# A change to a kernel

A Trainium2 kernel in raw Bass. Each change is traced through the code before it is run; then its result is given, and at the end why.

## The inputs

From the reference program:

~~~python
kernel_name = 'mk_seq_postln_d2_jaxref_r8_158de6'
~~~

The reference program's inputs, by name, type and shape:

~~~text
L0_attn_x: float32 [2, 1024, 128]
L0_attn_W_attn: float32 [128, 384]
L0_attn_b_attn: float32 [384]
L0_attn_W_proj: float32 [128, 128]
L0_attn_b_proj: float32 [128]
L0_attn_score_gain: float32 []
L0_ffn_gate_w: float32 [16, 128]
L0_ffn_Wg: float32 [16, 512, 128]
L0_ffn_Wu: float32 [16, 512, 128]
L0_ffn_Wd: float32 [16, 128, 512]
L0_ffn_Sg: float32 [256, 128]
L0_ffn_Su: float32 [256, 128]
L0_ffn_Sd: float32 [128, 256]
L1_attn_W_dq: float32 [128, 32]
L1_attn_W_uq: float32 [32, 128]
L1_attn_W_dkv: float32 [128, 32]
L1_attn_W_uk: float32 [32, 128]
L1_attn_W_uv: float32 [32, 128]
L1_attn_W_o: float32 [128, 128]
L1_ffn_Wg: float32 [128, 8]
L1_ffn_W1: float32 [8, 128, 256]
L1_ffn_W3: float32 [8, 128, 256]
L1_ffn_W2: float32 [8, 256, 128]
~~~

## The kernel

This version passes the check below. Parts that the changes do not touch are left out, as marked.

~~~python
from contextlib import ExitStack
import concourse.bass as bass
from concourse import mybir
F32 = mybir.dt.float32
BF16 = mybir.dt.bfloat16
F16 = mybir.dt.float16
I32 = mybir.dt.int32
U32 = mybir.dt.uint32
ALU = mybir.AluOpType
ACT = mybir.ActivationFunctionType
AX = mybir.AxisListType
P = 128
B = 2
T = 1024
NT = B * T // P
KT = T // P
H = 16
D = P // H
HQ = 4
NQ = B * H // HQ
BANK = 512
REP = 3
ROWS = REP * REP * D
VW = 32
EPS_LN = 1e-5
STEPS = [(0,)] + [(kt, KT - kt) for kt in range(1, KT // 2)] + [(KT // 2,)]
NS = len(STEPS)
def pieces(s):
    out, at = [], 0
    for kt in STEPS[s]:
        out.append((kt, at, T - kt * P))
        at += T - kt * P
    return out, at
def cut(lo, hi, edges):
    out, at = [], lo
    while at < hi:
        nxt = min(hi, ((at - edges) // BANK + 1) * BANK + edges)
        out.append((at, nxt))
        at = nxt
    return out
def score_cuts(s):
    return [(kt, a, b, kt * P + a - at) for kt, at, n in pieces(s)[0] for a, b in cut(at, at + n, 0)]
def value_cuts(s):
    return [(kt, at + qa - kt * P, qa, qb) for kt, at, n in pieces(s)[0] for qa, qb in cut(kt * P, T, 0)]
def spread(main, extra):
    out, done = [], 0
    for n, item in enumerate(main):
# ... lines 48 to 65 left out
STEP_AT = [[job[0] for job in JOBS].index(s) for s in range(NS)] + [NJ]
RELU_AT = {(s, n): j for j, (s, kind, n) in enumerate(JOBS) if kind == "c"}
# ... lines 68 to 74 left out
EVAC_AT = RELU_AT[1, ACT_HEAD]
# ... lines 76 to 89 left out
MROWS = ROWS + REP
# ... lines 91 to 108 left out
def ffn_last(e):
    return max(p for p, (x, _) in enumerate(FFN) if x == e)
# ... lines 111 to 113 left out
def build(nc, a, out):
    with ExitStack() as whole:
        def sem(name):
            return whole.enter_context(nc.semaphore(name))
        def dram(name, shape, dt):
            return nc.dram_tensor(name, shape, dt, kind="Internal").ap()
        def sb(name, shape, dt, scope=whole):
            return scope.enter_context(nc.sbuf_tensor(name, shape, dt))
# ... lines 122 to 126 left out
        causal_ps = [whole.enter_context(nc.psum_tensor(f"causal_ps{i}", [P, T], F32)) for i in range(2)]
        tail_ps = whole.enter_context(nc.psum_tensor("tail_ps", [P, T], F32))
        acc_ps = whole.enter_context(nc.psum_tensor("acc_ps", [P, T], F32))
        slots = [*causal_ps, tail_ps]
        banks = [t[:, h * BANK:(h + 1) * BANK] for t in (causal_ps[0], causal_ps[1], tail_ps, acc_ps)
# ... lines 132 to 217 left out
        M = ExitStack()
# ... lines 219 to 224 left out
        S = sb("S", [P, NT, E0], F32, M)
# ... lines 226 to 244 left out
        slot = sb("slot", [P, NT * E0], I32, M)
# ... lines 246 to 271 left out
        N = ExitStack()
        latent = sb("latent", [2 * DC, B * T], F32, N)
        QM = sb("QM", [P, 2, HQ, T], BF16, N)
        KM = sb("KM", [P, 2, HQ, T], BF16, N)
        QE = sb("QE", [P, 2, HQ, T], BF16, N)
        KE = sb("KE", [P, 2, HQ, T], BF16, N)
        EX = sb("EX", [P, 2, HQ, T], F32, N)
# ... lines 279 to 289 left out
        Z_odd = sb("Z_odd", [P, NT, P], F32, N)
        N.close()
        F = ExitStack()
        gate1 = sb("gate1", [P, E1], F32, F)
        GG = sb("GG", [P, NT, E1], F32, F)
        rowF = sb("rowF", [P, 3, NT], F32, F)
        cmp_a = sb("cmp_a", [P, NT, E1, E1], F32, F)
        cmp_b = sb("cmp_b", [P, NT, E1, E1], F32, F)
        lower = sb("lower", [P, E1, E1], F32, F)
        rankF = sb("rankF", [P, NT, E1], F32, F)
        GW = sb("GW", [P, NT, E1], F32, F)
        WT = sb("WT", [P, E1, NT], F32, F)
        w1 = sb("w1", [P, HALF_E, F1], F32, F)
        w3 = sb("w3", [P, HALF_E, F1], F32, F)
        w2 = sb("w2", [P, HALF_E, F1 // P, P], F32, F)
        act_f = sb("act_f", [P, 2, BANK], F32, F)
        hid_f = sb("hid_f", [P, 2, F1 // P, BANK], F32, F)
        F.close()
        ln_var = sem("ln_var")
        ln_std = sem("ln_std")
        ln_rec = sem("ln_rec")
        ln_stat = sem("ln_stat")
        ln_x = sem("ln_x")
        res_in = sem("res_in")
        yt_full = sem("yt_full")
        yt_sb = sem("yt_sb")
        out_full = sem("out_full")
        z_sb = sem("z_sb")
        xt_full = sem("xt_full")
        xt_sb = sem("xt_sb")
        moe_w_in = sem("moe_w_in")
        sh_up = sem("sh_up")
        sh_act = sem("sh_act")
        sh_hid = sem("sh_hid")
        sh_down = sem("sh_down")
        sh_sum = sem("sh_sum")
        sh_out = sem("sh_out")
        logits = sem("logits")
        row_max = sem("row_max")
        exps = sem("exps")
        probs = sem("probs")
        xs_out = sem("xs_out")
        sc_full = sem("sc_full")
        counted = sem("counted")
        totalled = sem("totalled")
        search = sem("search")
        found = sem("found")
        thr_full = sem("thr_full")
        marked = sem("marked")
        ranked = sem("ranked")
        token_hot = sem("token_hot")
        listed = sem("listed")
        list_sb = sem("list_sb")
        idx_full = sem("idx_full")
        idx_sb = sem("idx_sb")
        masks_ready = sem("masks_ready")
        gathered = [sem(f"gathered{k}") for k in range(4)]
        weights = [sem(f"weights{k}") for k in range(4)]
        g_turned = sem("g_turned")
        g_sb = sem("g_sb")
        up_full = sem("up_full")
        gelu_done = sem("gelu_done")
        hid_done = sem("hid_done")
        down_full = sem("down_full")
        out_sb = sem("out_sb")
        scattered = [sem(f"scattered{i}") for i in range(2)]
        zeros_set = sem("zeros_set")
        zeros_out = sem("zeros_out")
        z_summed = sem("z_summed")
        z_in = [sem(f"z_in{n}") for n in range(CH)]
        w2_in = sem("w2_in")
        lat_full = sem("lat_full")
        lat_sb = sem("lat_sb")
# ... lines 363 to 368 stand in the diff
        mx_full = sem("mx_full")
        m_sb = sem("m_sb")
        m_chain = sem("m_chain")
        m_out = sem("m_out")
        exp_full = sem("exp_full")
        exp_done = sem("exp_done")
        exp_masked = sem("exp_masked")
        exp_summed = sem("exp_summed")
        e_out = sem("e_out")
        e_turned = sem("e_turned")
        e_normed = sem("e_normed")
        e_chain = sem("e_chain")
        f_gate_in = sem("f_gate_in")
        f_logits = sem("f_logits")
        f_max = sem("f_max")
        f_exp = sem("f_exp")
        f_win = [sem(f"f_win{i}") for i in range(HALF_E)]
        f_up = sem("f_up")
        f_act = sem("f_act")
        f_hid = sem("f_hid")
        f_y = sem("f_y")
        f_acc = sem("f_acc")
        block = whole.enter_context(nc.Block())
        def at_least(eng, s, value):
            if not isinstance(value, int) or value > 0:
                eng.wait_ge(s, value)
        def job_drained(eng, g, j):
            if j < 0:
                g, j = g - 1, j + NJ
            if BY_ACT[j]:
                at_least(eng, drained_act, N_ACT * g + ORDER_OF[j] + 1)
            else:
                at_least(eng, drained_dve, N_DVE * g + ORDER_OF[j] + 1)
        def maxima(par, n, scores, reduce, op, **how):
            hh, c = MAX[n]
            (o0, step, cnt), groups = MAX_JOBS[c]
            w = groups[0][2]
            return reduce(mx[:, par, hh, o0:o0 + step * (cnt - 1) + 1:step],
                          scores[:, 0:cnt * w].rearrange("p (c w) -> p c w", w=w), AX.X, op, **how)
        @block.sync
        def _(sp):
            sp.dma_start(w_attn[:, 0:2 * P], a["w_qk"]).then_inc(w_qk_in, 16)
            sp.dma_start(XT[:, 0:T], a["xT"][:, 0:T]).then_inc(xT_in[0], 16)
            sp.dma_start(b_cols[:, :], a["b_cols"]).then_inc(cols_in, 16)
            sp.dma_start(gain[:, :], a["gain"].broadcast_to([P, 1])).then_inc(cols_in, 16)
            sp.dma_start(w_attn[:, 2 * P:3 * P], a["w_v"]).then_inc(wv_in, 16)
            sp.dma_start(b_v[:, :], a["b_attn"][2 * P:3 * P].unsqueeze(0).broadcast_to([P, P])).then_inc(wv_in, 16)
            sp.dma_start(XT[:, T:2 * T], a["xT"][:, T:2 * T]).then_inc(xT_in[1], 16)
            sp.dma_start(w_proj[:, :], a["w_proj"]).then_inc(w_in, 16)
            sp.dma_start(YT[:, 0, 0:P], a["b_proj"].unsqueeze(0).broadcast_to([P, P])).then_inc(w_in, 16)
            sp.dma_start(X[:, :, :], a["x"].rearrange("(i p) c -> p i c", p=P)).then_inc(x_in, 16)
            def store_parts(layer, b):
                for n in range(REP):
                    for m, parts in enumerate((q_parts, k_parts)):
                        sp.wait_ge(part_done, 2 * REP * (B * layer + b) + 2 * n + m + 1)
                        quads = slice(b * (NQ // B), (b + 1) * (NQ // B))
                        sp.dma_start(parts[quads, :, n].rearrange("k d h t -> (k d) h t"), pt[:, m, n, :]
                                     ).then_inc(part_out[m][n], 16)
            def parts_stored(layer, b):
                for m in range(2):
                    for n in range(REP):
                        sp.wait_ge(part_out[m][n], 16 * (B * layer + b + 1))
            def load_stack(q_stack, k_stack, g, done):
                q, k = [(parts[g] if isinstance(g, int) else
                         parts[bass.ds(g, 1), :, :, :, :].rearrange("o d r h t -> (o d) r h t")).rearrange("d r h t -> d r (h t)")
                        for parts in (q_parts, k_parts)]
                sp.dma_start(q_stack[0:ROWS, :, :].rearrange("p h t -> p (h t)"),
                             q.rearrange("d r x -> (d r) x").unsqueeze(1).broadcast_to([D * REP, REP, HQ * T])
                             ).then_inc(done, 16)
                for n in range(REP):
                    sp.dma_start(k_stack[n:ROWS:REP, :, :].rearrange("p h t -> p (h t)"),
                                 k[:, n:n + 1, :].broadcast_to([D, REP, HQ * T])).then_inc(done, 16)
            def one_of_rows(dram_ap, g):
                return dram_ap[g] if isinstance(g, int) else dram_ap[bass.ds(g, 1), :, :].rearrange("o a b -> (o a) b")
            def load_quad(g, par):
                load_stack(QS[:, par, :, :], KS[:, par, :, :], g, stack_in[par])
            for b in range(B):
                store_parts(0, b)
                parts_stored(0, b)
                load_quad(b, b)
            for j in range(NQ // 2 - 1):
                sp.wait_ge(step_summed, (2 * j + 1) * NS)
                load_quad(2 * j + 2, 0)
                sp.wait_ge(step_summed, (2 * j + 2) * NS)
                load_quad(2 * j + 3, 1)
            sp.wait_ge(zeros_set, 1)
            sp.dma_start(moe_rows[1].rearrange("(i p) d -> p i d", p=P), Z[:, :, :]).then_inc(zeros_out, 16)
            sp.wait_ge(normed, NQ)
            for dst, src in ((gate_t[:, :], a["gate_t"]), (sg_t[:, :], a["sg_t"]), (su_t[:, :], a["su_t"]),
                             (sd_t[:, :, :], a["sd_t"].rearrange("(k p) d -> p k d", p=P))):
                sp.dma_start(dst, src).then_inc(moe_w_in, 16)
            def load_expert(e, k):
                for dst, name in ((wg, "wg_t"), (wu, "wu_t")):
                    sp.dma_start(dst[:, k, :], one_of(a[name], e)).then_inc(weights[k], 16)
                sp.dma_start(wd[:, k, :].rearrange("p (m d) -> p m d", d=P),
                             one_of(a["wd_t"], e).rearrange("(m p) d -> p m d", p=P)).then_inc(weights[k], 16)
            def one_of(ap, e):
                return ap[e] if isinstance(e, int) else ap[bass.ds(e, 1), :, :].rearrange("o a b -> (o a) b")
            for k in range(4):
                load_expert(k, k)
            for dst, src in ((w_down[:, 0:DC], a["w_dq"]), (w_down[:, DC:2 * DC], a["w_dkv"]),
                             (w_up[0:DC, 0, :], a["w_uq"]), (w_up[DC:2 * DC, 0, :], a["w_uk"]),
                             (w_up[DC:2 * DC, 1, :], a["w_uv"]), (w_o[:, :], a["w_o"])):
                sp.dma_start(dst, src).then_inc(w2_in, 16)
            for n in range(CH):
                sp.wait_ge(sh_sum, n + 1)
                sp.dma_start(moe_rows[0][n * BANK:(n + 1) * BANK, :].rearrange("(i p) d -> p i d", p=P),
                             Z[:, n * CT:(n + 1) * CT, :]).then_inc(sh_out, 16)
            sp.wait_ge(probs, 1)
            xs = xs_rows.rearrange("(i p) w -> p i w", p=P)
            sp.dma_start(xs[:, :, 0:P], X[:, :, :]).then_inc(xs_out, 16)
            sp.dma_start(xs[:, :, P:XW], S[:, :, :]).then_inc(xs_out, 16)
            with sp.Fori(0, E0 // 4 - 1) as j:
                for k in range(4):
                    sp.wait_ge(down_full, 4 * j + k + 1)
                    load_expert(4 * j + 4 + k, k)
            for i in range(2):
                sp.wait_ge(scattered[i], 16 * NH * E0 // 2)
            for n in range(CH):
                for z, rows in zip((Z, Z_odd), moe_rows):
                    sp.dma_start(z[:, n * CT:(n + 1) * CT, :],
                                 rows[n * BANK:(n + 1) * BANK, :].rearrange("(i p) d -> p i d", p=P)).then_inc(z_in[n], 16)
            def load_max(g, par):
                load_stack(QM[:, par, :, :], KM[:, par, :, :], g, max_in[par])
            def store_max(g):
                sp.wait_ge(m_sb, g + 1)
                sp.dma_start(one_of_rows(m_rows, g).rearrange("r (h t) -> h r t", t=P), mparts[:, :, :]).then_inc(m_out, 16)
            def load_exp(g, par):
                sp.wait_ge(m_out, 16 * (g + 1))
# ... lines 498 to 503 stand in the diff
                load_max(b, b)
            sp.wait_ge(ones_set, 1)
            for par in range(2):
                sp.wait_ge(first_full, len(MAX) * (par + 1))
                load_max(2 + par, par)
                store_max(par)
                load_exp(par, par)
            for j in range(NQ // 2 - 2):
                for par in range(2):
                    sp.wait_ge(max_full, len(MAX) * (2 * j + 1 + par))
                    load_max(2 * j + 4 + par, par)
                    store_max(2 * j + 2 + par)
                    sp.wait_ge(exp_summed, NS * (2 * j + 1 + par))
                    load_exp(2 * j + 2 + par, par)
            for par in range(2):
                store_max(NQ - 2 + par)
                sp.wait_ge(exp_summed, NS * (NQ - 3 + par))
                load_exp(NQ - 2 + par, par)
            sp.wait_ge(max_full, len(MAX) * (NQ - 2))
            sp.dma_start(gate1[:, :], a["gate1"]).then_inc(f_gate_in, 16)
            def load_ffn(e, k):
                for dst, name in ((w1, "w1"), (w3, "w3")):
                    sp.dma_start(dst[:, k, :], one_of(a[name], e)).then_inc(f_win[k], 16)
                sp.dma_start(w2[:, k, :, :], one_of(a["w2"], e).rearrange("(m p) d -> p m d", p=P)
                             ).then_inc(f_win[k], 16)
            for e in range(E1):
                if e >= HALF_E:
                    sp.wait_ge(f_y, ffn_last(e - HALF_E) + 1)
                load_ffn(e, e % HALF_E)
            for n in range(CH):
                sp.wait_ge(ln_x, 3 * CH + n + 1)
                sp.dma_start(out[n * BANK:(n + 1) * BANK, :].rearrange("(i p) d -> p i d", p=P),
                             X[:, n * CT:(n + 1) * CT, :]).then_inc(finish, 16)
            sp.wait_ge(finish, 16 * CH)
        @block.tensor
        def _(pe):
            pe.wait_ge(w_qk_in, 16)
            for m in range(2 * B):
                b = m // 2
                pe.wait_ge(xT_in[b], 16)
                if m > 1:
                    pe.wait_ge(rest_done, m - 1)
                for n in range(T // BANK):
                    mm = pe.matmul(causal_ps[m % 2][:, n * BANK:(n + 1) * BANK],
                                   w_attn[:, (m % 2) * P:(m % 2 + 1) * P],
                                   XT[:, b * T + n * BANK:b * T + (n + 1) * BANK], start=True, stop=True)
                mm.then_inc(proj_full, 1)
                if m % 2:
                    at_least(pe, v_sb, b)
                    pe.wait_ge(wv_in, 16 * 2)
                    for i in range(KT):
                        mm = pe.matmul(tail_ps[:, i * P:(i + 1) * P], XT[:, b * T + i * P:b * T + (i + 1) * P],
                                       w_attn[:, 2 * P:3 * P], start=True, stop=True)
                    mm.then_inc(v_full, 1)
            for b in range(B):
                pe.wait_ge(corr_ready, b + 1)
                for i in range(KT - 1):
                    mm = pe.matmul(acc_ps[:, b * BANK + i * H:b * BANK + (i + 1) * H],
                                   proj[:, 2 * b, i * P:(i + 1) * P], k_heads[:, b, i, :], start=True, stop=True)
                mm.then_inc(corr_full, 1)
            pe.wait_ge(w_in, 16 * 2)
            pe.wait_ge(rest_done, 2 * REP * (B - 1) + 2)
            pe.wait_ge(v_sb, B)
            pe.wait_ge(consts, 2)
            def fill(g, par, j):
                s, kind, n = JOBS[j]
                job_drained(pe, g, PREV[j])
                if j == TURN_AT + HELD:
                    at_least(pe, lifted, g)
                (causal if kind == "c" else tail)(slots[SLOT[j]], par, s, n).then_inc(filled, 1)
            def causal(slot, par, s, hh):
                for kt, c0, c1, q0 in score_cuts(s):
                    mm = pe.matmul(slot[:, c0:c1], KS[0:ROWS, par, hh, kt * P:(kt + 1) * P],
                                   QS[0:ROWS, par, hh, q0:q0 + c1 - c0], start=True, stop=True)
                return mm
            def tail(slot, par, s, n):
                i, h0, per, stride = TAIL[n]
                w = T - (i + 1) * P
                for hh in range(h0, h0 + per):
                    at = (hh - h0) * stride
                    for c0, c1 in cut(0, w, 0):
                        mm = pe.matmul(slot[:, at + c0:at + c1], QS[0:ROWS, par, hh, i * P:(i + 1) * P],
                                       KS[0:ROWS, par, hh, (i + 1) * P + c0:(i + 1) * P + c1], start=True, stop=True)
                return mm
            def sums(g, par, s, powered):
                rp, cuts = (par + s) % 2, value_cuts(s)
                def group(k):
                    kt, c0, qa, qb = cuts[k]
# ... lines 592 to 603 left out
                    for hh in range(HQ):
                        src, w = (R4, VS[:, par, kt, hh * VW:(hh + 1) * VW]) if powered else (R1, sum_sel[:, :])
                        last = powered and kt == STEPS[-2 if qb <= BANK else -1][0]
                        mm = pe.matmul(acc_ps[hh * VW:(hh + 1) * VW, qa:qb], w,
                                       src[:, rp, hh, c0:c0 + qb - qa],
                                       start=(kt == 0 and not powered), stop=last, tile_position=(0, hh * VW))
# ... lines 610 to 618 left out
            def quad(g, k, par, first=False):
                pe.wait_ge(stack_in[par], 16 * STACK_DMAS * (k + 1))
                for s in range(NS):
# ... lines 622 to 632 left out
                    at = EVAC_AT - STEP_AT[s] + 2 if s == 1 else 4
                    for job in jobs[:2] + spread(jobs[2:4], early) + jobs[4:at] + spread(jobs[max(at, 4):], late):
# ... lines 635 to 681 left out
            def route(n, gate, experts, done, bank=0, first=0):
                for i in range(n * CT, (n + 1) * CT):
                    at = (i - first) * experts
                    mm = pe.matmul(banks[bank][:, at:at + experts], XT[:, i * P:(i + 1) * P], gate[:, :],
# ... lines 686 to 721 left out
            for c, flag in ((0, above), (1, equal)):
                pe.matmul(banks[2][:, c * 2 * P:(c + 1) * 2 * P], before_t[:, :],
                          flag[:, :, :].rearrange("p i e -> p (i e)"), start=True, stop=False, skip_group_check=True)
                for h in range(2):
# ... lines 726 to 730 left out
                    for n, (cnt, w) in enumerate(more):
                        mm = pe.matmul(banks[2][:, c * 2 * P + h * P:c * 2 * P + (h + 1) * P],
                                       cnt.broadcast_to([P, P]), w[:, :], start=False,
                                       stop=(h == 1 and n == len(more) - 1), skip_group_check=True)
# ... lines 735 to 758 left out
                    pe.wait_ge(g_sb, 4 * j + k - 1)
                for h in range(NH):
                    mm = pe.transpose(banks[k % 2][:, h * P:(h + 1) * P], G[:, k, h, 0:P], ident[:, :])
                mm.then_inc(g_turned, 1)
            def expert_up(j, k):
                pe.wait_ge(weights[k], 16 * 3 * (j + 1))
                pe.wait_ge(g_sb, 4 * j + k + 1)
                for m in range(I0 // P):
                    if isinstance(j, int) and j == 0:
                        at_least(pe, hid_done, 4 * k + m - 3)
                    else:
                        pe.wait_ge(hid_done, 16 * j + 4 * k + m - 3)
                    for w, c in ((wg, 0), (wu, 1)):
                        mm = pe.matmul(banks[2 + m][:, c * CAP:(c + 1) * CAP], w[:, k, m * P:(m + 1) * P],
                                       GT[:, k % 2, :], start=True, stop=True)
                    mm.then_inc(up_full, 1)
            def expert_down(j, k):
                pe.wait_ge(hid_done, 16 * j + 4 * k + 4)
                if k >= 2 or not isinstance(j, int) or j > 0:
                    pe.wait_ge(out_sb, 4 * j + k - 1)
                for h in range(NH):
                    for m in range(I0 // P):
                        mm = pe.matmul(banks[6 + k % 2][:, h * P:(h + 1) * P], hid_e[:, k % 2, m, h * P:(h + 1) * P],
                                       wd[:, k, m * P:(m + 1) * P], start=(m == 0), stop=(m == I0 // P - 1))
                mm.then_inc(down_full, 1)
            def four_experts(j, first=False, last=False):
                for k in range(4):
                    expert_up(j, k)
                    if k < 3:
                        turn_tokens(j, k + 1)
                    elif not last:
                        turn_tokens(j + 1, 0)
                    if k > 0:
                        expert_down(j, k - 1)
                    elif not first:
                        expert_down(j - 1, 3)
            turn_tokens(0, 0)
            four_experts(0, first=True)
            with pe.Fori(1, E0 // 4 - 1) as j:
                four_experts(j)
            four_experts(E0 // 4 - 1, last=True)
            expert_down(E0 // 4 - 1, 3)
            pe.wait_ge(w2_in, 16 * 6)
            for m in range(2 * B):
                b, r0 = m // 2, DC * (m % 2)
                if m % 2 == 0:
                    chunks = range(b * CH // B, (b + 1) * CH // B)
                    for n in chunks:
                        pe.wait_ge(ln_x, CH + n + 1)
                        for i in range(CT):
                            mm = pe.transpose(banks[4 + n][:, i * P:(i + 1) * P], X[:, n * CT + i, :], ident[:, :])
                        mm.then_inc(xt_full, 1)
                    for n in chunks:
                        pe.wait_ge(xt_sb, CH + n + 1)
                        pe.matmul(banks[4 + n][0:2 * DC, :], w_down[:, :], XT[:, n * BANK:(n + 1) * BANK],
                                  start=True, stop=True).then_inc(lat_full, 1)
                    pe.wait_ge(lat_sb, (b + 1) * CH // B)
                if m > 1:
                    pe.wait_ge(rest_done, 2 * REP * B + m - 1)
                for n in range(T // BANK):
                    mm = pe.matmul(causal_ps[m % 2][:, n * BANK:(n + 1) * BANK], w_up[r0:r0 + DC, 0, :],
                                   latent[r0:r0 + DC, b * T + n * BANK:b * T + (n + 1) * BANK], start=True, stop=True)
                mm.then_inc(proj_full, 1)
                if m % 2:
                    at_least(pe, v_sb, B + b if b else 0)
                    for i in range(KT):
                        mm = pe.matmul(tail_ps[:, i * P:(i + 1) * P], latent[DC:2 * DC, b * T + i * P:b * T + (i + 1) * P],
                                       w_up[DC:2 * DC, 1, :], start=True, stop=True)
                    mm.then_inc(v_full, 1)
            pe.wait_ge(rest_done, 2 * REP * B + 2 * (REP - 1) * (B - 1) + 2)
            pe.wait_ge(v_sb, 2 * B)
            def row_scores(slot, par, n):
                hh, c = MAX[n]
# ... lines 832 to 839 stand in the diff
                    at += w
                return mm
            def max_job(g, par, n):
                at_least(pe, max_done, len(MAX) * (g - 2) + n - 1)
                if n < 2:
                    at_least(pe, m_sb, g)
                    at_least(pe, e_normed, g - 2)
                row_scores(tail_ps[:, n % 2 * BANK:(n % 2 + 1) * BANK], par, n).then_inc(max_full, 1)
            def first_job(g, i):
                i += len(MAX) * g
                at_least(pe, first_max, i - 5)
                row_scores(banks[i % 6], g, i % len(MAX)).then_inc(first_full, 1)
                if i == len(MAX) + FIRST_TURN - 1:
                    turn_max(0, acc_ps)
            def turn_max(g, slot=tail_ps):
                pe.wait_ge(mx_ready, g + 1)
                pe.transpose(slot[0:HQ * KT, 0:P], mxt[:, :, :], ident[:, :]).then_inc(mx_full, 1)
            def exp_scores(g, par, s, hh):
                cuts = score_cuts(s)
                def one(n):
# ... lines 860 to 867 stand in the diff
            def exp_sums(g, par, s):
                rp, cuts = (par + s) % 2, value_cuts(s)
                def group(k):
                    kt, c0, qa, qb = cuts[k]
                    if k == 0:
                        pe.wait_ge(exp_masked, HQ * NS * g + HQ * (s + 1))
                        if s == 0:
                            at_least(pe, e_out, g)
                            pe.wait_ge(v_ready, NQ + g + 1)
                    for hh in range(HQ):
                        mm = pe.matmul(acc_ps[hh * VW:(hh + 1) * VW, qa:qb], VS[:, par, kt, hh * VW:(hh + 1) * VW],
                                       EX[:, rp, hh, c0:c0 + qb - qa], start=(kt == 0),
                                       stop=(kt == STEPS[-2 if qb <= BANK else -1][0]), tile_position=(0, hh * VW))
                    if k == len(cuts) - 1:
                        mm.then_inc(exp_summed, 1)
                return [(2 * (qb - qa), lambda k=k: group(k)) for k, (_, _, qa, qb) in enumerate(cuts)]
            def turn_exp(g):
                pe.wait_ge(e_out, g + 1)
                for i in range(KT):
                    mm = pe.transpose(tail_ps[:, i * P:(i + 1) * P], Esb[:, i * P:(i + 1) * P], ident[:, :])
                mm.then_inc(e_turned, 1)
            def run_all(jobs):
                for _, job in jobs:
                    job()
            def among(jobs, extra):
                out, done, passed, total = [], 0, 0, sum(w for w, _ in jobs)
                for w, job in jobs:
                    while done < len(extra) and passed + w / 2 >= total * (done + 0.5) / len(extra):
                        out.append(extra[done])
                        done += 1
                    out.append((w, job))
                    passed += w
                return out + extra[done:]
            def max_part(g, par, s):
                return [(0, lambda n=n: max_job(g, par, n)) for n in range(MAX_AT[s], MAX_AT[s + 1])]
            pe.wait_ge(masks_ready, 5)
            for g in range(2):
                pe.wait_ge(max_in[g], 16 * STACK_DMAS)
                for i in range(len(MAX)):
                    first_job(g, i)
            pe.wait_ge(first_max, 2 * len(MAX))
            def project_first(n, part):
                if part == 0:
                    at_least(pe, e_normed, NQ - 2)
                    if n:
                        pe.wait_ge(yt_sb, CH + n)
                    turn_y(1, n, 4)
                else:
                    if n:
                        pe.wait_ge(z_sb, CH + n)
                    times_w(1, n, 5)
            def exp_quad(g, k, par, with_max, first=False, turn_maxima=True, beside=None):
                pe.wait_ge(exp_in[par], 16 * (STACK_DMAS + 1) * (k + 1))
                if with_max:
                    pe.wait_ge(max_in[par], 16 * STACK_DMAS * (k + 2))
                for hh in range(2):
                    run_all(exp_scores(g, par, 0, hh))
                if first:
                    turn_max(1, acc_ps)
                    pe.wait_ge(m_sb, 2)
                else:
                    if turn_maxima:
                        turn_max(g + 1)
                    run_all(exp_sums(g - 1, 1 - par, NS - 1))
                run_all(exp_scores(g, par, 0, 2))
                if not first:
                    pe.wait_ge(m_sb, g + 2 if turn_maxima else NQ)
                    at_least(pe, e_normed, g - 1)
                    if not turn_maxima:
                        pe.wait_ge(yt_sb, CH + CH // B)
                        pe.wait_ge(z_sb, CH + CH // B)
                    turn_exp(g - 1)
                run_all(exp_scores(g, par, 0, 3))
# ... lines 941 to 1026 left out
        def _(act):
            def rests(layer, b, n, m):
                return 2 * REP * b + 2 * n + m + 1 if layer == 0 else 2 * REP * B + 2 * (REP - 1) * b + 2 * (n - 1) + m + 1
            def cut_parts(layer, b, values, rest_of):
                for n in range(REP):
                    for m in range(2):
# ... lines 1033 to 1037 left out
                        src = (causal_ps[m][:, :] if layer and n == 0 else
# ... lines 1039 to 1157 left out
            def exps_of(g, par, s, hh):
# ... lines 1159 to 1162 left out
                act.activation(EX[:, rp, hh, 0:width], causal_ps[hh % 2][:, 0:width], ACT.Exp,
# ... lines 1164 to 1223 left out
        def _(dve):
# ... lines 1225 to 1248 left out
            for b in range(B):
                q, k = proj[:, 2 * b, :], proj[:, 2 * b + 1, :]
                dve.wait_ge(proj_full, 2 * b + 1)
                dve.tensor_scalar(q, causal_ps[0][:, :], b_cols[:, 0:1], gain_sign[:, :],
                                  ALU.add, ALU.mult).then_inc(rest_done, 1)
                dve.wait_ge(proj_full, 2 * b + 2)
                link(dve.tensor_scalar(k, causal_ps[1][:, :], b_cols[:, 1:2], 0.0, ALU.add, ALU.add,
# ... lines 1256 to 1272 left out
            def keep(par, s, hh, slot):
                rp, width = (par + s) % 2, pieces(s)[1]
                return dve.tensor_scalar(R1[:, rp, hh, 0:width], slot[:, 0:width], 0.0, None, ALU.max)
            def add_up(par, n, slot):
                i, h0, per, stride = TAIL[n]
                w = T - (i + 1) * P
                return dve.tensor_reduce(tails[:, par, i, h0:h0 + per],
                                         slot[:, 0:per * stride].rearrange("p (h w) -> p h w", w=stride)[:, :, 0:w],
# ... lines 1281 to 1443 left out
            link(dve.scalar_tensor_tensor(slot[:, :], rank_a[:, :], big, rank_b[:, :], ALU.add, ALU.add))
            dve.tensor_scalar(slot_hi[:, :], slot[:, :], 4, None, ALU.logical_shift_right)
            link(dve.tensor_scalar(slot_lo[:, :], slot[:, :], 15, None, ALU.bitwise_and))
# ... lines 1447 to 1522 left out
            for b in range(B):
                take_rests(1, b, projE, causal_ps)
# ... lines 1525 to 1687 left out
        def _(pool):
# ... lines 1689 to 1707 left out
            def quad(g, par, last=False):
                for s in range(NS):
# ... lines 1710 to 1715 left out
                    for _, at, _ in pieces(s)[0]:
                        pool.affine_select(out=R4[:, rp, :, at:at + P], in_=R4[:, rp, :, at:at + P], compare_op=ALU.is_ge,
                                           fill=0.0, base=0, pattern=[[0, HQ], [1, P]], channel_multiplier=-1
                                           ).then_inc(masked, 1)
                    for n, (_, at, width) in enumerate(pieces(s)[0]):
                        cols = slice(at, at + (width if n else P))
# ... lines 1722 to 1734 left out
                                   ).then_inc(corr_ready, 1)
            pool.memset(Z[:, :, :], 0.0).then_inc(zeros_set, 1)
            pool.wait_ge(upto_ready, 4)
            sum_later_keys(0)
            pool.wait_ge(v_sb, 1)
            take_v(0, 0)
            sum_later_keys(1)
            pool.wait_ge(v_sb, B)
            quad(0, 0)
            pool.wait_ge(x_in, 16)
            pool.wait_ge(w_in, 16 * 2)
            pool.tensor_tensor(X[:, :, :], X[:, :, :], YT[:, 0, 0:P].unsqueeze(1).broadcast_to([P, NT, P]),
                               ALU.add).then_inc(res_in, 1)
            quad(1, 1)
            with pool.Fori(1, NQ // 2 - 1) as j:
                quad(2 * j, 0)
                quad(2 * j + 1, 1)
            quad(NQ - 2, 0)
            quad(NQ - 1, 1, last=True)
            pool.wait_ge(normed, NQ)
            def link(n, ins):
                ins.then_inc(pool_chain, 1)
                pool.wait_ge(pool_chain, n)
            pool.iota(iota_i[:, :], pattern=[[0, P // E0], [1, E0]], base=0, channel_multiplier=0)
            link(1, pool.memset(same_e[:, :], 0.0))
            for o in range(-(P // E0) + 1, P // E0):
                link(o + 8 + 1, pool.affine_select(out=same_e[:, :], in_=same_e[:, :], compare_op=ALU.not_equal, fill=1.0,
                                                   base=o * E0, pattern=[[-1, P]], channel_multiplier=1))
            link(17, pool.memset(own_e[:, :, :], 1.0))
            pool.affine_select(out=before_e[:, :], in_=same_e[:, :], compare_op=ALU.is_gt, fill=0.0, base=0,
                               pattern=[[1, P]], channel_multiplier=-1).then_inc(masks_ready, 1)
            link(18, pool.memset(rank_a[:, 0:P], 1.0))
            pool.affine_select(out=before_t[:, :], in_=rank_a[:, 0:P], compare_op=ALU.is_gt, fill=0.0, base=0,
                               pattern=[[1, P]], channel_multiplier=-1).then_inc(masks_ready, 1)
            link(19, pool.affine_select(out=own_e[:, :, :], in_=own_e[:, :, :], compare_op=ALU.is_ge, fill=0.0, base=0,
                                        pattern=[[-16, 8], [0, 16]], channel_multiplier=1))
            link(20, pool.affine_select(out=own_e[:, :, :], in_=own_e[:, :, :], compare_op=ALU.is_ge, fill=0.0, base=15,
                                        pattern=[[16, 8], [0, 16]], channel_multiplier=-1))
            link(21, pool.tensor_copy(is_e[:, :], own_e[:, :, 0]))
            link(22, pool.memset(own_hi[:, :, :], 0.0))
            for e in range(8):
                link(23 + e, pool.affine_select(out=own_hi[:, :, :], in_=own_hi[:, :, :], compare_op=ALU.not_equal,
                                                fill=1.0, base=-16 * e, pattern=[[-1, 16], [0, 8]],
                                                channel_multiplier=1))
            link(31, pool.tensor_copy(iota16[:, :], iota_i[:, 0:16]))
            link(32, pool.iota(iota_i[:, 0:NT], pattern=[[P, NT]], base=0, channel_multiplier=1))
            pool.tensor_copy(token[:, :], iota_i[:, 0:NT]).then_inc(masks_ready, 1)
            pool.wait_ge(masks_ready, 3)
            pool.nop().then_inc(masks_ready, 1)
            def gather(e):
                if e >= 4:
                    pool.wait_ge(g_sb, e - 3)
                for h in range(NH):
                    pool.indirect_dma_start(out=G[:, e % 4, h, :], out_offset=None, in_=xs_rows,
                                            in_offset=bass.IndirectOffsetOnAxis(ap=idx[:, e, h:h + 1].bitcast(U32), axis=0)
                                            ).then_inc(gathered[e % 4], 16)
            def scatter(e):
                pool.wait_ge(out_sb, e + 1)
                if e >= 2:
                    pool.wait_ge(scattered[e % 2], 16 * NH * (e // 2))
                for h in range(NH):
                    pool.indirect_dma_start(out=moe_rows[e % 2], in_=out_e[:, e % 4, h, :], in_offset=None,
                                            out_offset=bass.IndirectOffsetOnAxis(ap=idx[:, e, h:h + 1].bitcast(U32), axis=0),
                                            compute_op=ALU.add).then_inc(scattered[e % 2], 16)
            pool.wait_ge(idx_sb, 1)
            pool.wait_ge(xs_out, 16 * 2)
            for e in range(4):
                gather(e)
            pool.wait_ge(sh_out, 16 * CH)
            pool.wait_ge(zeros_out, 16)
            gather(4)
            for e in range(E0):
                if e + 5 < E0:
                    gather(e + 5)
# ... lines 1809 to 1814 stand in the diff
                               pattern=[[1, P]], channel_multiplier=-1).then_inc(masks_ready, 1)
            pool.wait_ge(v_sb, B + 1)
            for par in range(2):
                take_v(par, par)
            pool.wait_ge(masks_ready, 5)
            pool.wait_ge(v_ready, NQ + 2)
            pool.memset(KE[64:96, :, :, :], 1.0).then_inc(ones_set, 1)
            pool.wait_ge(ones_set, 1)
            def hide_later(g, par, take=True):
                for s in range(NS):
                    for hh in range(HQ):
                        pool.wait_ge(exp_done, HQ * NS * g + HQ * s + hh + 1)
                        pool.tensor_tensor(pacer[:, par, s, hh:hh + 1], eps_ln[:, :], eps_ln[:, :], ALU.add)
                        for _, at, _ in pieces(s)[0]:
                            diag = EX[:, (par + s) % 2, hh, at:at + P]
                            ins = pool.affine_select(out=diag, in_=diag, compare_op=ALU.is_ge, fill=0.0, base=0,
                                                     pattern=[[1, P]], channel_multiplier=-1)
                        ins.then_inc(exp_masked, 1)
                    if s == 1 and take:
                        pool.wait_ge(exp_summed, NS * g)
                        take_v(g + 1, 1 - par)
            hide_later(0, 0, take=False)
            pool.wait_ge(v_sb, 2 * B)
            hide_later(1, 1)
            with pool.Fori(1, NQ // 2 - 1) as j:
                hide_later(2 * j, 0)
                hide_later(2 * j + 1, 1)
            hide_later(NQ - 2, 0)
            pool.wait_ge(max_full, len(MAX) * (NQ - 2))
            link(34, pool.memset(lower[:, :, :], 1.0))
            pool.affine_select(out=lower[:, :, :], in_=lower[:, :, :], compare_op=ALU.is_gt, fill=0.0, base=0,
                               pattern=[[1, E1], [-1, E1]], channel_multiplier=0).then_inc(masks_ready, 1)
            hide_later(NQ - 1, 1, take=False)
def _column_major(a):
    return a.reshape(a.shape[0], -1, HQ, D).transpose(0, 1, 3, 2).reshape(a.shape[0], -1)
_INS = {
    "x": ("L0_attn_x", lambda a: a.reshape(B * T, P)),
    "xT": ("L0_attn_x", lambda a: a.reshape(B * T, P).T),
    "w_qk": ("L0_attn_W_attn", lambda a: _column_major(a[:, 0:2 * P])),
    "w_v": ("L0_attn_W_attn", lambda a: a[:, 2 * P:3 * P]),
    "b_attn": ("L0_attn_b_attn", lambda a: a),
    "b_cols": ("L0_attn_b_attn", lambda a: _column_major(a[None, 0:2 * P]).reshape(2, P).T),
    "w_proj": ("L0_attn_W_proj", lambda a: a),
    "b_proj": ("L0_attn_b_proj", lambda a: a),
    "gain": ("L0_attn_score_gain", lambda a: a.reshape(1)),
    "gate_t": ("L0_ffn_gate_w", lambda a: a.T),
    "wg_t": ("L0_ffn_Wg", lambda a: a.transpose(0, 2, 1)),
    "wu_t": ("L0_ffn_Wu", lambda a: a.transpose(0, 2, 1)),
    "wd_t": ("L0_ffn_Wd", lambda a: a.transpose(0, 2, 1)),
    "sg_t": ("L0_ffn_Sg", lambda a: a.T),
    "su_t": ("L0_ffn_Su", lambda a: a.T),
    "sd_t": ("L0_ffn_Sd", lambda a: a.T),
    "w_dq": ("L1_attn_W_dq", lambda a: a),
    "w_uq": ("L1_attn_W_uq", lambda a: _column_major(a)),
    "w_dkv": ("L1_attn_W_dkv", lambda a: a),
    "w_uk": ("L1_attn_W_uk", lambda a: _column_major(a)),
    "w_uv": ("L1_attn_W_uv", lambda a: a),
    "w_o": ("L1_attn_W_o", lambda a: a),
    "gate1": ("L1_ffn_Wg", lambda a: a),
    "w1": ("L1_ffn_W1", lambda a: a),
    "w3": ("L1_ffn_W3", lambda a: a),
    "w2": ("L1_ffn_W2", lambda a: a),
}
def kernel(**inputs):
    import numpy as _np
    import concourse.bacc as _bacc
    from concourse.bass_utils import run_bass_kernel_spmd as _run
    nc = _bacc.Bacc("TRN2", target_bir_lowering=False, num_devices=1)
    arrays, aps = {}, {}
    for name, (source, lay) in _INS.items():
        arr = _np.ascontiguousarray(lay(_np.asarray(inputs[source])))
        arrays[f"in_{name}"] = arr
        aps[name] = nc.dram_tensor(f"in_{name}", arr.shape, mybir.dt.from_np(arr.dtype), kind="ExternalInput").ap()
# ... lines 1888 to 1891 left out
~~~

## The check

Each version is built for the chip and then run in the instruction-level simulator with its race detector on. The run must end, and the outputs must be finite and agree with the reference within bounds. A version can fail by a data race, a semaphore race, a deadlock, NaN or inf, wrong values, a read of memory that it has not written, or a refusal by the build. The simulator fills memory that was never written with NaN and refuses most reads of bytes that still belong to an earlier tile.

## Change 1, to the kernel above

~~~diff
--- before.py
+++ after.py
@@ -363,6 +363,7 @@
         max_in = [sem(f"max_in{i}") for i in range(2)]
         exp_in = [sem(f"exp_in{i}") for i in range(2)]
         ones_set = sem("ones_set")
+        pads_set = sem("pads_set")
         max_full = sem("max_full")
         max_done = sem("max_done")
         mx_ready = sem("mx_ready")
@@ -498,6 +499,7 @@
                 load_stack(QE[:, par, :, :], KE[:, par, :, :], g, exp_in[par])
                 sp.dma_start(QE[ROWS:MROWS, par, :, :].rearrange("r h t -> r (h t)"), one_of_rows(m_rows, g)
                              ).then_inc(exp_in[par], 16)
+            sp.wait_ge(pads_set, 4)
             for b in range(B):
                 store_parts(1, b)
                 parts_stored(1, b)
@@ -832,8 +834,8 @@
                 at = 0
                 for i, k0, w in MAX_JOBS[c][1]:
                     diag = k0 + w == (i + 1) * P
-                    mm = pe.matmul(slot[:, at:at + w], QM[0:ROWS, par, hh, i * P:(i + 1) * P],
-                                   KM[0:ROWS, par, hh, k0:k0 + w], start=True, stop=not diag, skip_group_check=True)
+                    mm = pe.matmul(slot[:, at:at + w], QM[:, par, hh, i * P:(i + 1) * P],
+                                   KM[:, par, hh, k0:k0 + w], start=True, stop=not diag, skip_group_check=True)
                     if diag:
                         mm = pe.matmul(slot[:, at + w - P:at + w], mask[:, :], identb[:, :],
                                        start=False, stop=True, skip_group_check=True)
@@ -860,8 +862,8 @@
                     kt, c0, c1, q0 = cuts[n]
                     if n == 0:
                         at_least(pe, exp_done, HQ * NS * g + HQ * s + hh - 1)
-                    mm = pe.matmul(causal_ps[hh % 2][:, c0:c1], KE[0:MROWS, par, hh, kt * P:(kt + 1) * P],
-                                   QE[0:MROWS, par, hh, q0:q0 + c1 - c0], start=True, stop=True)
+                    mm = pe.matmul(causal_ps[hh % 2][:, c0:c1], KE[:, par, hh, kt * P:(kt + 1) * P],
+                                   QE[:, par, hh, q0:q0 + c1 - c0], start=True, stop=True)
                     if n == len(cuts) - 1:
                         mm.then_inc(exp_full, 1)
                 return [(c1 - c0, lambda n=n: one(n)) for n, (_, c0, c1, _) in enumerate(cuts)]
@@ -1809,6 +1811,9 @@
                 scatter(e)
             for i in range(2):
                 pool.wait_ge(scattered[i], 16 * NH * E0 // 2)
+            for n, rows in enumerate((QM[64:P, :, :, :], KM[64:P, :, :, :], QE[64:P, :, :, :], KE[96:P, :, :, :])):
+                pool.memset(rows.rearrange("p a h t -> p (a h t)").bitcast(F32), 0.0).then_inc(pads_set, 1)
+                pool.wait_ge(pads_set, n + 1)
             pool.tensor_copy(identb[:, :], ident[:, :])
             link(33, pool.memset(mask_f[:, :], 0.0))
             pool.affine_select(out=mask[:, :], in_=mask_f[:, :], compare_op=ALU.is_ge, fill=NEG, base=0,
~~~

### Trace

1. Hunks in order.
 - Hunk 1 adds a semaphore `pads_set`.
 - Hunk 2 adds `sp.wait_ge(pads_set, 4)` on the sync queue, before the layer-1 `store_parts`/`load_max` loop.
 - Hunk 3 widens both operands of the `row_scores` matmul from `0:ROWS` to all partitions of `QM` and `KM`.
 - Hunk 4 widens the `exp_scores` matmul from `0:MROWS` to all partitions of `KE` and `QE`.
 - Hunk 5 adds four Pool memsets to 0.0 after the final `scattered` waits. They cover `QM[64:P]`, `KM[64:P]`, `QE[64:P]` and `KE[96:P]`; each increments `pads_set`, and Pool waits after each.

2. Numbers. D = 128//16 = 8, so ROWS = 3·3·8 = 72 and MROWS = 75. The stack DMAs fill partitions 0..71 of each tensor. The `m_rows` DMA fills `QE[72:75]`. The wider matmuls therefore contract over 53 or 56 additional partitions, so each of those needs a writer.

3. Does every partition have a writer before PE reads it?
 - `QM` and `KM`: rows 0..71 come from `load_stack`, rows 72..127 from the memset of 64..127.
 - `QE`: rows 0..71 from the stack, 72..74 from `m_rows`, 75..127 from the memset.
 - `KE`: rows 0..71 from the stack; rows 72..95 keep the 1.0 of `pool.memset(KE[64:96, :, :, :], 1.0)`; rows 96..127 get zero.

 The slices take both `par` values, all HQ heads and all T columns. No row is left NaN.

4. Values. Row scores gain 56 products of 0·0. In exp scores, rows 72..74 are 1·m as before. Rows 75..95 are `KE` one times `QE` zero, giving 0, and rows 96..127 are 0·0. Could the ones in `KE` rows 75..95 meet something nonzero later? Of `QE`, each later `load_exp` writes only `QE[0:72]` and `QE[72:75]`, so the padding stays zero for every quad. The sums do not change.

5. Do the memsets clobber loaded rows 64..71? For `QM` and `KM`, the first `load_max(b, b)` stands after `sp.wait_ge(pads_set, 4)` on the same queue. The DMA is issued only after that wait, and the fourth increment follows all four memsets. Pool waits on 1, 2, 3, 4 in turn, so the count cannot reach 4 while an earlier memset is still running. For `QE`, `load_exp` comes later on the same queue and is held the same way. `KE[64:96]` overlaps stack rows 64..71; `sp.wait_ge(ones_set, 1)` precedes the first `load_exp`, and that line is unchanged.

6. Is PE ordered after the padding? `first_job` is behind `pe.wait_ge(max_in[g], 16 * STACK_DMAS)`. Those increments come from DMAs issued after the `pads_set` wait, so the chain is memset, `pads_set`, sync queue, DMA, `max_in`, PE. For the exp side, `exp_in[par]` hangs on DMAs issued after both `pads_set` and `ones_set`. Later trips reload rows 0..74 under the existing guards. These reloads never write the padding, so they add no write-after-read hazard on it. Both chains are complete.

7. Address reuse is the serious question. `N` opens after earlier scopes, and the printed lines show the pattern `N.close()` then `F = ExitStack()`. So `QM`, `KM`, `QE` and `KE` probably lie over MoE or layer-0 attention buffers. Previously `QM` was first written by a DMA after layer-1 projection; now Pool writes it right after the scatters. Which old readers could still be active?
 - `out_e` and `idx`: Pool has waited for `scattered[0]` and `scattered[1]` at 16·NH·E0/2, so every scatter has read its source and indices.
 - `wd`, `hid_e`, `wg`, `wu`, `G`, `GT`: the last `scatter(E0-1)` waited for `out_sb` ≥ E0, which follows the last `expert_down`. That waited for `hid_done`, which follows the ups, which waited for `g_sb` and `weights`.
 - Shared-expert buffers: Pool waited for `sh_out` ≥ 16·CH, which follows every `sh_sum`.
 - `S`: its store to `xs` is covered by `xs_out` ≥ 32.
 - Ranking masks and `slot`: consumed before `idx_sb`, which Pool waited on.
 - Layer-0 attention: Pool waited for `normed` ≥ NQ, and routing came after it.

 What remains is DVE or ACT scratch used after the scatters, in the layer norm after `z_summed`. Its declarations and addresses are left out. The sync queue already writes `Z_odd`, another `N` tensor, at this same point under the same `scattered` waits, which bears out the timing for those bytes only.

8. Neighbouring `N` tensors: `Z_odd` and `latent` are allocated in the same stack as `QM`, so they are disjoint from the memset ranges.

9. Deadlock? The sync queue stops at `pads_set` 4. Pool reaches its memsets needing only the scatters, whose inputs (`weights`, `xs_out`, `sh_out`, `zeros_out`) were all issued earlier on the sync queue. The `z_in` loads are also issued before the new wait, so DVE's sum is not held up by it. After the memsets Pool waits for `v_sb` B+1, which needs PE projections from `X`, `w2_in` and `ln_x`; none waits on the layer-1 stores in its first trips. Later, `rest_done` and `part_done` proceed once sync resumes. There is no cycle.

10. Semaphore counting: `pads_set` has one incrementing engine, four increments, and waits of 1..4 on Pool and 4 on sync. No other increment can meet them. The inserted code does not touch `pool_chain`, so `link(33, …)` keeps its number. One more semaphore joins a list whose printed part is short of the 256 on the core, of which some are reserved.

11. Legality. `QM[64:P]` flattens to [64, 2·4·1024] = 8192 bf16, viewed as 4096 fp32; the row is contiguous and 16 KiB. Each tensor's row is itself a whole multiple of 4 bytes. Starts at partitions 64 and 96 with 64 and 32 rows sit on quadrant boundaries. Pool writes SBUF, not PSUM. The fp32 zero pattern is also bf16 zero.

12. Matmul shape. Both operands now have K = 128 from partition 0, still bf16, and output columns are cut at BANK as before. The diagonal `mask`/`identb` matmul already contracts over 128 partitions into the same output partitions, so the accumulation group is unaffected.

13. Weighing. Coverage, zero products, and ordering to sync and PE all close on printed lines. The riskiest new access is the early memset of `QM[64:P]` over reused addresses; it is closed by `pool.wait_ge(scattered[i], 16 * NH * E0 // 2)` together with `sh_out`, `xs_out` and `normed`. A small doubt remains over unseen scratch. The forecast is that the version passes.

Verdict before the run: it passes the check (chance of passing: 87 in 100).

### Result

The version passed the check. It also gave the right result on a Trainium2 chip.

## Why change 1 passed

A near version failed with a data race:

~~~text
RaceCondition: Serialization hazard (Pool instruction with Q7 core 2 writing SBUF partitions 96-111 then Pool instruction with Q7 core 0 writing SBUF partitions 96-111): the earlier instruction is Pool instruction #314 and engine Pool is only synchronized with Pool instructions through #247 when the current instruction issues; two Q7 cores both reading, or both writing, the same 16 SBUF partitions at the same time can corrupt data and hang the Pool engine (seen on trn2 hardware). Make the Pool engine wait for the earlier instruction's completion before it issues the current one.
Earlier instruction:
[cut]
~~~

From that version to this one:

~~~diff
--- before.py
+++ after.py
@@ -1812,6 +1812,7 @@
             for i in range(2):
                 pool.wait_ge(scattered[i], 16 * NH * E0 // 2)
-            for rows in (QM[64:P, :, :, :], KM[64:P, :, :, :], QE[64:P, :, :, :], KE[96:P, :, :, :]):
+            for n, rows in enumerate((QM[64:P, :, :, :], KM[64:P, :, :, :], QE[64:P, :, :, :], KE[96:P, :, :, :])):
                 pool.memset(rows.rearrange("p a h t -> p (a h t)").bitcast(F32), 0.0).then_inc(pads_set, 1)
+                pool.wait_ge(pads_set, n + 1)
             pool.tensor_copy(identb[:, :], ident[:, :])
             link(33, pool.memset(mask_f[:, :], 0.0))
~~~

The version holds because the new Pool memsets run one at a time. `QM[64:P]`, `KM[64:P]` and `QE[64:P]` start at partition 64, while `KE[96:P]` starts at 96. Counting cores from the operand's start, core 2 of a 64-start memset writes 64 + 32 = 96 to 111, and core 0 of the `KE` memset writes those same partitions.

The near version lacked only `pool.wait_ge(pads_set, n + 1)`. Its message names exactly this: core 2 writing 96-111, then core 0 writing 96-111, with Pool synchronized only through #247 when #314 was the earlier instruction. The message names no operands, but core 0 on 96-111 needs a start at 96, which among the printed Pool operands only `KE[96:P]` has, and the added waits follow only these four memsets, so the pair is a 64-start memset followed by the `KE` one. The bytes lie in different tensors, but the rule, stated in the message, counts partitions.

The third wait, value 3, orders all three 64-start memsets before `KE`. The fourth also holds back `pool.tensor_copy(identb[:, :], ident[:, :])`, which follows on the same engine; no run shown tests that pair alone. The GPSIMD page supports the background: consecutive Pool instructions are not a barrier between Q7 cores.

The padding reaches PE through `sp.wait_ge(pads_set, 4)` and the later stack DMAs.

The trace in hindsight. The forecast was right, but the trace never raised the risk that the near run exposes: two Q7 cores on the same partitions. Step 5 decided the case as far as it went; it quoted the waits 1, 2, 3, 4 but credited them only with keeping the count honest for the sync queue.

Step 13 is false in "The riskiest new access is the early memset of `QM[64:P]`": the near run failed on partitions 96-111, which fits `KE[96:P]` after a 64-start memset.

Step 7 left DVE or ACT scratch and addresses open, as those lines are left out; the passing run reports no race there. Step 12's 128 partitions for `mask` rest on a declaration that is left out.

To carry over. When consecutive Pool instructions start at different partitions, work out which Q7 core of each serves which 16 partitions, even if their tensors are disjoint, and look for a completion wait between any two whose cores differ on the same partitions.
